# A change to a kernel

A Trainium2 kernel in Tile for eight cores. Each change is traced through the code before it is run; then its result is given, and at the end why.

## The reference

~~~python
import numpy as np
import jax
import jax.numpy as jnp
def _softmax(x, axis=-1):
    return jax.nn.softmax(x, axis=axis)
def _gelu(x):
    return jax.nn.gelu(x, approximate=True)
def _silu(x):
    return jax.nn.silu(x)
def _sigmoid(x):
    return jax.nn.sigmoid(x)
def _layernorm(x, axis=-1, eps=1e-5):
    m = jnp.mean(x, axis=axis, keepdims=True)
    v = jnp.var(x, axis=axis, keepdims=True)
    return (x - m) / jnp.sqrt(v + eps)
def _scatter_add(tgt, idx, src, axis=0):
    return tgt.at[idx].add(src)
def _segment_sum(src, seg, n):
    return jax.ops.segment_sum(src, seg, n)
kernel_name = 'mk_rec_standalone_d1_rec_724ae1'
def setup_float32(seed: int = 0):
    np.random.seed(seed)
    _w = jnp.asarray
    def _rec_inputs():
        import jax
        import jax.numpy as jnp
        _rk = jax.random.key(0)
        r_feature_emb = 7.22013e-05 + 1.00017 * jax.random.normal(jax.random.fold_in(_rk, 1), (4096, 32, 64), jnp.float32)
        return r_feature_emb
    r_feature_emb = _rec_inputs()
    def _L0_rec_setup():
        import jax, jax.numpy as jnp
        import numpy as np
        from itertools import combinations
        NUM_FIELDS = 32
        EMBED = 64
        PAIRS = np.array(list(combinations(range(NUM_FIELDS), 2)), dtype=np.int32)
        key = jax.random.key(0)
        k1, k2 = jax.random.split(key)
        feature_emb = jax.random.normal(k1, (4096, NUM_FIELDS, EMBED), dtype=jnp.float32)
        W = jax.random.normal(k2, (PAIRS.shape[0], EMBED, EMBED), dtype=jnp.float32) * (1.0 / np.sqrt(EMBED))
        return {'feature_emb': feature_emb, 'W': W}
    _L0_rec_all = _L0_rec_setup()
    _L0_rec_in = {k: v for k, v in _L0_rec_all.items() if k in ('W', )}
    del _L0_rec_all
    return {
        "r_feature_emb": r_feature_emb,
        "L0_rec_W": _L0_rec_in["W"],
    }
def reference_float32(r_feature_emb, L0_rec_W):
    import jax
    import jax.numpy as jnp
    def _L0_rec_ref(feature_emb, W):
        import jax, jax.numpy as jnp
        import numpy as np
        from itertools import combinations
        NUM_FIELDS = 32
        EMBED = 64
        PAIRS = np.array(list(combinations(range(NUM_FIELDS), 2)), dtype=np.int32)
        idx_i = jnp.asarray(PAIRS[:, 0])
        idx_j = jnp.asarray(PAIRS[:, 1])
        v_i = feature_emb[:, idx_i, :]
        v_j = feature_emb[:, idx_j, :]
        proj = jnp.einsum('bpe,pfe->bpf', v_i, W)
        return proj * v_j
    y = _L0_rec_ref(r_feature_emb, L0_rec_W)
    return y
_drawn_inputs = setup_float32
def setup_float32(seed=0):
    import zlib
    import numpy as np
    out = dict(_drawn_inputs(seed))
    spreads = {}
    factors = {}
    for name, (base, spread) in spreads.items():
        noise = np.random.default_rng([zlib.crc32(name.encode()), seed]).standard_normal(out[name].shape)
        drawn = base * np.exp(spread * noise) if base else spread * noise
        out[name] = jnp.asarray(drawn.astype(out[name].dtype))
    for name, factor in factors.items():
        out[name] = (out[name] * factor).astype(out[name].dtype)
    return out
def setup_inputs():
    return {k: jnp.asarray(v).astype(jnp.bfloat16) for k, v in setup_float32(0).items()}
def reference(**inputs):
    out = reference_float32(**{k: v.astype(jnp.float32) for k, v in inputs.items()})
    return jax.tree.map(lambda v: v.astype(jnp.bfloat16), out)
~~~

## The kernel

This version passes the check below.

~~~python
from contextlib import ExitStack
from concourse import bass, mybir
from concourse.libnrt import PhysicalAddress, get_dma_mask_from_physical, logical_to_physical_core_id
from concourse.masks import make_identity
NF = 32
E = 64
NP = 496
CP = 32
SUB = 8
HEAD = 2 * SUB
NT = 4
NB = 4
LAG = 2
GROUPS = [list(range(8))]
ARRIVAL = [(1, 2), (4, 5, 6), (3, 7)]
SEMS = len(ARRIVAL) + 2
BF = mybir.dt.bfloat16
F32 = mybir.dt.float32
ENG = mybir.EngineType
OFF = [i * (NF - 1) - i * (i - 1) // 2 for i in range(NF)]
def input_shard_spec():
    return {"r_feature_emb": (("core_a", "core_b", "hbm"), None, None)}
def segments(p0, p1):
    out = []
    for i in range(NF - 1):
        lo, hi = max(p0, OFF[i]), min(p1, OFF[i] + NF - 1 - i)
        if lo < hi:
            out.append((i, lo, hi, i + 1 + lo - OFF[i]))
    return out
def chip_cores(arm):
    me = arm.logical % 8
    return me, [logical_to_physical_core_id(arm.logical - me + r, arm.node_id_4) for r in range(8)]
def kernel(tc, ins, outs):
    nc = tc.nc
    x = ins["r_feature_emb"].rearrange("(t b) f e -> t b (f e)", b=128)
    w = ins["L0_rec_W"].rearrange("p f e -> (p f) e")
    out = outs[0].rearrange("(k t b) p f -> k t b (p f)", b=128, t=NT)
    chunks = [(0, HEAD)] + [(p, p + CP) for p in range(HEAD, NP, CP)]
    rounds = [(c, t) for c in range(len(chunks)) for t in range(NT)]
    with (
        tc.sbuf_pool(name="const", bufs=1) as const,
        tc.sbuf_pool(name="wt", bufs=2) as wt_pool,
        tc.sbuf_pool(name="xt", bufs=4) as xt_pool,
        tc.sbuf_pool(name="stage", bufs=6) as st_pool,
        tc.sbuf_pool(name="slots", bufs=1) as sl_pool,
        tc.psum_pool(name="pt", bufs=2) as pt_pool,
        tc.psum_pool(name="pm", bufs=3) as pm_pool,
        tc.manual_schedule(engines={ENG.SP, ENG.PE, ENG.Activation, ENG.DVE, ENG.Pool}),
        ExitStack() as stack,
    ):
        slots = [[None] + [sl_pool.tile([128, CP * E], BF, name=f"slot{b}_{p}") for p in range(1, 8)] for b in range(NB)]
        wns = [const.tile([128, (b - a) // SUB, 4, E], BF, name=f"wn{a}") for a, b in chunks]
        cc = stack.enter_context(
            tc.collective(
                replica_groups=GROUPS,
                shared_outs=[s[:] for sl in slots for s in sl[1:]] + [wn[:] for wn in wns[1:]],
                sems=SEMS * NB + 1,
                alternate_barrier_sems=True,
            )
        )
        early = cc.sems[SEMS * NB]
        landed = [cc.sems[SEMS * b : SEMS * b + len(ARRIVAL)] for b in range(NB)]
        credit = [cc.sems[SEMS * b + len(ARRIVAL)] for b in range(NB)]
        done = [cc.sems[SEMS * b + len(ARRIVAL) + 1] for b in range(NB)]
        warm = const.tile([128, 1], BF, name="warm")
        nc.vector.memset(warm[:], 0.0)
        nc.scalar.copy(warm[:], warm[:])
        ident = const.tile([128, 128], BF, name="ident")
        make_identity(nc, ident[:])
        xs = [const.tile([128, NF * E], BF, name=f"x{t}") for t in range(NT)]
        near = (HEAD + 1) * E
        first = (SUB + 1) * E
        def load_w(c, **kw):
            p0, p1 = chunks[c]
            src = w[p0 * E : p1 * E, :].rearrange("(u q s) e -> q u (s e)", q=128, s=4)
            nc.sync.dma_start(out=wns[c][:].rearrange("q u s e -> q u (s e)"), in_=src, **kw)
        def load_x(t, a, b, **kw):
            nc.sync.dma_start(out=xs[t][:, a:b], in_=x[t][:, a:b], **kw)
        load_w(0)
        load_x(0, 0, first)
        load_x(0, first, near)
        for t in range(1, NT):
            load_x(t, 0, near)
        pid = nc.sync.partition_id()
        root = pid == 0
        peer = pid != 0
        load_w(1, cond=peer)
        for t in range(NT):
            load_x(t, near, NF * E, cond=root)
        def flip_w(c, wt, u, m, copies):
            ps = pt_pool.tile([E, 8, 128], BF, name="ps")
            for k in range(m):
                for s in range(4):
                    nc.tensor.transpose(ps[:, 4 * k + s, :], wns[c][:, u + k, s, :], ident[:])
            for k in range(m):
                copies[k](
                    wt[:, (u + k) * 512 : (u + k + 1) * 512].rearrange("e (q s) -> e q s", s=4),
                    ps[:, 4 * k : 4 * k + 4, :].rearrange("e s q -> e q s"),
                )
        def flip_x(c, t):
            fields = [i for i, *_ in segments(*chunks[c])]
            ps = pt_pool.tile([E, 8, 128], BF, name="ps")
            xt = xt_pool.tile([E, 8, 128], BF, name="xt")
            for k, i in enumerate(fields):
                nc.tensor.transpose(ps[:, k, :], xs[t][:, i * E : (i + 1) * E], ident[:])
            nc.scalar.copy(xt[:, : len(fields), :], ps[:, : len(fields), :])
            return xt, fields[0]
        def project(c, xt, i0, wt, pm, h, b):
            p0, p1 = chunks[c]
            for i, lo, hi, j in segments(b, b + SUB):
                nc.tensor.matmul(
                    pm[:, (lo - h) * E : (hi - h) * E],
                    xt[:, i - i0, :],
                    wt[:, (lo - p0) * E : (hi - p0) * E],
                    start=True,
                    stop=True,
                )
        def scale(c, t, st, pm, h, a, b):
            p0, p1 = chunks[c]
            for i, lo, hi, j in segments(a, b):
                nc.vector.tensor_mul(
                    st[:, (lo - p0) * E : (hi - p0) * E],
                    pm[:, (lo - h) * E : (hi - h) * E],
                    xs[t][:, j * E : (j + hi - lo) * E],
                )
        def store(k, c, t, src, a, b):
            p0, p1 = chunks[c]
            nc.sync.dma_start(
                out=out[k, t][:, a * E : b * E], in_=src[:, (a - p0) * E : (b - p0) * E], cond=root
            )
        stages = []
        def loan(rnd):
            c = rnd // 2
            return (c, 1 + c % 2) if rnd % 2 == 0 and 2 <= c < len(chunks) else (None, None)
        def settle(rnd):
            lent, lender = loan(rnd)
            for arm in tc.SwitchCoreId([ENG.Pool], n=128):
                me, phys = chip_cores(arm)
                if me:
                    used = [stages[rnd][:]] + ([wns[lent][:]] if me == lender else [])
                    n = get_dma_mask_from_physical(arm.pa.phys, phys[0]).bit_count() * len(used)
                    cc.wait_inc(done[rnd % NB], n, acquire_for_writing=used, block_collective=True)
                elif rnd >= NB:
                    cc.wait_inc(done[rnd % NB], 7, block_collective=True)
        def lend_early():
            for arm in tc.SwitchCoreId([ENG.Pool], n=128):
                me, phys = chip_cores(arm)
                mask = get_dma_mask_from_physical(phys[1], phys[0])
                if me == 0:
                    cc.wait_entry_barrier(synchronizes=[])
                    cc.wait_inc(early, mask.bit_count(), acquire=[wns[1][:]])
                elif me == 1:
                    to = PhysicalAddress.from_phys(phys[0], node_id=arm.node_id_4)
                    cc.remote_dma(
                        wns[1][:], wns[1][:], remote_sem=early, pid=to.pnc, routing_id=to.rid, dma_engine_mask=mask
                    )
        def exchange(rnd):
            c, t = rounds[rnd]
            p0, p1 = chunks[c]
            cols = (p1 - p0) * E
            buf = rnd % NB
            sl = slots[buf]
            st = stages[rnd]
            lent, lender = loan(rnd)
            for arm in tc.SwitchCoreId([ENG.Pool], n=128):
                me, phys = chip_cores(arm)
                def path(r):
                    to = PhysicalAddress.from_phys(phys[r], node_id=arm.node_id_4)
                    return to, get_dma_mask_from_physical(arm.pa.phys, phys[r])
                to, mask = path(0 if me else 1)
                if me:
                    (group,) = [g for g, who in enumerate(ARRIVAL) if me in who]
                    how = dict(
                        remote_sem=landed[buf][group],
                        local_sem=done[buf],
                        dma_engine_mask=mask,
                        pid=to.pnc,
                        routing_id=to.rid,
                    )
                    if rnd >= NB:
                        cc.wait_inc(credit[buf], 1, block_collective=True)
                    cc.remote_dma(sl[me][:, :cols], st[:, :cols], **how)
                    if me == lender:
                        cc.remote_dma(wns[lent][:], wns[lent][:], **how)
                else:
                    if rnd >= NB:
                        signals, free = [], 0xFFFF
                        for p in range(1, 8):
                            to, mask = path(p)
                            bit = mask & free & -(mask & free)
                            free &= ~bit
                            signals.append(
                                bass.RemoteDMATransfer(
                                    srcs=[],
                                    dsts=[bass.Dst(None, rid=to.rid, pnc=to.pnc, write_sem=credit[buf].sem)],
                                    dma_engine_mask=bit,
                                )
                            )
                        nc.gpsimd.clobber_nop([nc.gpsimd.lower_ap(s[:]) for s in sl[1:]])
                        cc.remote_dma_fused(signals, local_sem=done[buf])
                    for g, who in enumerate(ARRIVAL):
                        n = sum(
                            get_dma_mask_from_physical(phys[p], phys[0]).bit_count() * (2 if p == lender else 1)
                            for p in who
                        )
                        got = [sl[p][:] for p in who] + ([wns[lent][:]] if lender in who else [])
                        cc.wait_inc(landed[buf][g], n, acquire=got)
        def drain(rnd, who):
            c, t = rounds[rnd]
            for p in who:
                store(p, c, t, slots[rnd % NB][p], *chunks[c])
        near_peers, side_peers, far_peers = ARRIVAL
        order = {1: [(0, near_peers)], 3: [(0, side_peers), (0, far_peers)] + [(1, who) for who in ARRIVAL]}
        for k in range(LAG, len(rounds)):
            order.setdefault(min(k + LAG, len(rounds) - 1), []).extend((k, who) for who in ARRIVAL)
        lend_early()
        wt = None
        for rnd, (c, t) in enumerate(rounds):
            p0, p1 = chunks[c]
            n = (p1 - p0) // SUB
            if rnd == 0:
                wt = wt_pool.tile([E, CP * E], BF, name="wt")
                flip_w(c, wt, 0, 1, [nc.vector.tensor_copy])
                flips = [flip_x(c, t)]
                flip_w(c, wt, 1, 1, [nc.scalar.copy])
            elif t == 0:
                wt = wt_pool.tile([E, CP * E], BF, name="wt")
                for u in range(0, n, 2):
                    flip_w(c, wt, u, 2, [nc.scalar.copy] * 2)
            if rnd + 1 < len(rounds):
                flips.append(flip_x(*rounds[rnd + 1]))
            xt, i0 = flips[rnd]
            st = st_pool.tile([128, CP * E], BF, name="st")
            stages.append(st)
            step = 2 * SUB if rnd else SUB
            for h in range(p0, p1, step):
                pm = pm_pool.tile([128, 2 * SUB * E], F32, name="pm")
                for b in range(h, h + step, SUB):
                    project(c, xt, i0, wt, pm, h, b)
                scale(c, t, st, pm, h, h, h + step)
                if rnd == 0:
                    store(0, c, t, st, h, h + step)
            if rnd:
                store(0, c, t, st, p0, p1)
            if rnd >= NB:
                settle(rnd - NB)
            exchange(rnd)
            if rnd == 1:
                for k in range(NT):
                    load_x(k, near, NF * E, cond=peer)
            if rnd + 2 < len(chunks):
                load_w(rnd + 2, cond=peer)
            for k, who in order.get(rnd, ()):
                drain(k, who)
        for k in range(len(rounds) - NB, len(rounds)):
            settle(k)
~~~

## The check

Each version is built for the chip and then run in the instruction-level simulator with its race detector on. The run must end, and the outputs must be finite and agree with the reference within bounds. A version can fail by a data race, a semaphore race, a deadlock, NaN or inf, wrong values, a read of memory that it has not written, or a refusal by the build. The simulator fills memory that was never written with NaN and refuses most reads of bytes that still belong to an earlier tile. Tile gives a tile its slot at its first write; tiles of one tag take their slots in the order in which the code first writes them, while other ready work may be reordered; a deadlock over slots is found when the kernel is built. The race detector takes semaphore waits and drains, with what follows from them, as order. Queue order serves between TensorE's matmuls and transposes, except in the row-tile case below; on another engine it does not order a compute instruction's write after an earlier compute instruction's read, whatever the distance. It also counts as data races, when nothing orders them, two engines on one PSUM bank and 32-partition quadrant, reads included; two matmuls from different row tiles of one tiling mode into one bank and quadrant; and two Pool instructions in which different Q7 cores both read or both write the same 16 partitions, the cores being counted from each operand's start partition. A wait on an engine's compute instruction covers its earlier compute instructions. Most reads of SBUF or PSUM bytes last written under another tensor's name are refused, padding included.

## Change 1, to the kernel above

~~~diff
--- before.py
+++ after.py
@@ -13,6 +13,9 @@
 LAG = 2
 GROUPS = [list(range(8))]
 ARRIVAL = [(1, 2), (4, 5, 6), (3, 7)]
+LENDER = 2
+EARLY_LENDER = 4
+BORROWERS = (0, 1)
 SEMS = len(ARRIVAL) + 2
 BF = mybir.dt.bfloat16
 F32 = mybir.dt.float32
@@ -84,7 +87,8 @@
         pid = nc.sync.partition_id()
         root = pid == 0
         peer = pid != 0
-        load_w(1, cond=peer)
+        reader = pid > BORROWERS[-1]
+        load_w(1, cond=reader)
         for t in range(NT):
             load_x(t, near, NF * E, cond=root)
         def flip_w(c, wt, u, m, copies):
@@ -131,29 +135,38 @@
         stages = []
         def loan(rnd):
             c = rnd // 2
-            return (c, 1 + c % 2) if rnd % 2 == 0 and 2 <= c < len(chunks) else (None, None)
+            return (c, LENDER) if rnd % 2 == 0 and 2 <= c < len(chunks) else (None, None)
         def settle(rnd):
             lent, lender = loan(rnd)
             for arm in tc.SwitchCoreId([ENG.Pool], n=128):
                 me, phys = chip_cores(arm)
                 if me:
-                    used = [stages[rnd][:]] + ([wns[lent][:]] if me == lender else [])
-                    n = get_dma_mask_from_physical(arm.pa.phys, phys[0]).bit_count() * len(used)
+                    used = [stages[rnd][:]]
+                    n = get_dma_mask_from_physical(arm.pa.phys, phys[0]).bit_count()
+                    if me == lender:
+                        used.append(wns[lent][:])
+                        n += sum(get_dma_mask_from_physical(arm.pa.phys, phys[q]).bit_count() for q in BORROWERS)
                     cc.wait_inc(done[rnd % NB], n, acquire_for_writing=used, block_collective=True)
                 elif rnd >= NB:
                     cc.wait_inc(done[rnd % NB], 7, block_collective=True)
         def lend_early():
             for arm in tc.SwitchCoreId([ENG.Pool], n=128):
                 me, phys = chip_cores(arm)
-                mask = get_dma_mask_from_physical(phys[1], phys[0])
-                if me == 0:
+                if me in BORROWERS:
+                    mask = get_dma_mask_from_physical(phys[EARLY_LENDER], phys[me])
                     cc.wait_entry_barrier(synchronizes=[])
                     cc.wait_inc(early, mask.bit_count(), acquire=[wns[1][:]])
-                elif me == 1:
-                    to = PhysicalAddress.from_phys(phys[0], node_id=arm.node_id_4)
-                    cc.remote_dma(
-                        wns[1][:], wns[1][:], remote_sem=early, pid=to.pnc, routing_id=to.rid, dma_engine_mask=mask
-                    )
+                elif me == EARLY_LENDER:
+                    for q in BORROWERS:
+                        to = PhysicalAddress.from_phys(phys[q], node_id=arm.node_id_4)
+                        cc.remote_dma(
+                            wns[1][:],
+                            wns[1][:],
+                            remote_sem=early,
+                            pid=to.pnc,
+                            routing_id=to.rid,
+                            dma_engine_mask=get_dma_mask_from_physical(arm.pa.phys, phys[q]),
+                        )
         def exchange(rnd):
             c, t = rounds[rnd]
             p0, p1 = chunks[c]
@@ -170,18 +183,32 @@
                 to, mask = path(0 if me else 1)
                 if me:
                     (group,) = [g for g, who in enumerate(ARRIVAL) if me in who]
-                    how = dict(
+                    if rnd >= NB:
+                        cc.wait_inc(credit[buf], 1, block_collective=True)
+                    cc.remote_dma(
+                        sl[me][:, :cols],
+                        st[:, :cols],
                         remote_sem=landed[buf][group],
                         local_sem=done[buf],
                         dma_engine_mask=mask,
                         pid=to.pnc,
                         routing_id=to.rid,
                     )
-                    if rnd >= NB:
-                        cc.wait_inc(credit[buf], 1, block_collective=True)
-                    cc.remote_dma(sl[me][:, :cols], st[:, :cols], **how)
                     if me == lender:
-                        cc.remote_dma(wns[lent][:], wns[lent][:], **how)
+                        for q in BORROWERS:
+                            to, mask = path(q)
+                            cc.remote_dma(
+                                wns[lent][:],
+                                wns[lent][:],
+                                remote_sem=landed[buf][group],
+                                local_sem=done[buf],
+                                dma_engine_mask=mask,
+                                pid=to.pnc,
+                                routing_id=to.rid,
+                            )
+                    elif me in BORROWERS and lender:
+                        n = get_dma_mask_from_physical(phys[lender], phys[me]).bit_count()
+                        cc.wait_inc(landed[buf][group], n, acquire=[wns[lent][:]])
                 else:
                     if rnd >= NB:
                         signals, free = [], 0xFFFF
@@ -232,15 +259,15 @@
             xt, i0 = flips[rnd]
             st = st_pool.tile([128, CP * E], BF, name="st")
             stages.append(st)
-            step = 2 * SUB if rnd else SUB
+            step = 2 * SUB if rnd > 1 else SUB
             for h in range(p0, p1, step):
                 pm = pm_pool.tile([128, 2 * SUB * E], F32, name="pm")
                 for b in range(h, h + step, SUB):
                     project(c, xt, i0, wt, pm, h, b)
                 scale(c, t, st, pm, h, h, h + step)
-                if rnd == 0:
+                if rnd < 2:
                     store(0, c, t, st, h, h + step)
-            if rnd:
+            if rnd > 1:
                 store(0, c, t, st, p0, p1)
             if rnd >= NB:
                 settle(rnd - NB)
@@ -249,7 +276,7 @@
                 for k in range(NT):
                     load_x(k, near, NF * E, cond=peer)
             if rnd + 2 < len(chunks):
-                load_w(rnd + 2, cond=peer)
+                load_w(rnd + 2, cond=reader)
             for k, who in order.get(rnd, ()):
                 drain(k, who)
         for k in range(len(rounds) - NB, len(rounds)):
~~~

### Trace

1. The hunks, in order.
   - Constants: `LENDER = 2`, `EARLY_LENDER = 4`, `BORROWERS = (0, 1)`.
   - `reader = pid > BORROWERS[-1]` replaces `peer` on `load_w(1)`, so core 1 no longer loads `wns[1]`, and core 0 still does not.
   - `loan` always names core 2. `settle` changes the `done` count of the lender.
   - `lend_early`: core 4 sends `wns[1]` to cores 0 and 1 on `early`, and both wait.
   - `exchange`: core 2 sends `wns[lent]` twice, and core 1 gains a wait on `landed[buf][0]`.
   - Round 1 now works in steps of 8 pairs: two `pm` tiles and two stores.
   - The later `load_w(rnd + 2)` also takes `cond=reader`.

2. Who writes `wns` on core 1? There are 16 chunks: `(0,16)` and fifteen of 32 pairs, so `c` runs 0..15.
   - Chunk 0 comes from the unconditional `load_w(0)`.
   - Chunk 1 comes from `lend_early`.
   - Chunks 2..15 come from `loan(rnd)`, which is non-empty for even `rnd` with `2 <= rnd // 2 < 16`, that is rounds 4, 6, ..., 30.
   - Every chunk therefore has one writer on core 1. Core 0 gets the same set, as before.
   - The first read of chunk `c` is `flip_w` at round `4c`, and its loan is taken at round `2c`: chunk 2 at 4 against 8, chunk 15 at 30 against 60. Chunk 1 is acquired before round 0 and read at round 4.
   - Both waits carry `acquire=[wns[...][:]]`, so the transposes have a local writer to follow. No unwritten read appears.

3. Has the lender its own copy in time? Core 2 is a reader. `load_w(rnd + 2)` in round 0 loads chunk 2, and in round 13 chunk 15, while the lends happen in rounds 4 and 30. Core 4 satisfies `pid > 1` and loads chunk 1 before `lend_early()`. The remote DMA names `wns[...]` as its source, so it depends on that load.

4. Do the `early` counts agree? Core 4 sends with `get_dma_mask_from_physical(arm.pa.phys, phys[q])`. The borrower counts `get_dma_mask_from_physical(phys[EARLY_LENDER], phys[me])`, the same pair in the same direction. Each core's own `early` gets one transfer.
   - Core 1 now calls `cc.wait_entry_barrier(synchronizes=[])` and later sends data into core 0's slots. Is that transfer left unguarded? The barrier wait stands earlier on the same Pool stream, and the slots on core 0 have no earlier user.
   - Before the change core 1 lent and core 0 alone waited explicitly. A core that calls the barrier and later issues remote transfers already exists in core 0, with its `remote_dma_fused`.

5. Counts at core 0 in round 4. `landed[0][0]` receives core 1's stage, core 2's stage and core 2's loan. The wait computes `* (2 if p == lender else 1)` over `(1, 2)`: mask(1→0) + 2·mask(2→0). Core 2 issues one stage transfer and a loan with `q = 0`, both on mask(2→0), group 0. They agree, and `got` includes `wns[lent][:]`.

6. Counts at core 1. Its `landed[buf][0]` receives only the loan with `q = 1`. Core 2 signals its own `group`, which is 0, and core 1 waits on its own `group`, also 0, because `(1, 2)` is one entry. `n` is mask(2→1). In loan rounds core 1 matches `elif me in BORROWERS and lender`; in other rounds `lender` is `None` and the wait is absent, as is the send.

7. Could the loan of round 8 meet core 1's wait of round 4? Both use `landed[0][0]`, since loans sit in buffers 0 and 2 alternately. Core 0's round-4 receipt of core 1's stage does not prove the wait finished, because core 1 sends its stage first and waits after. Tracing further:
   - Core 1's round-5 `remote_dma` stands after its round-4 wait on Pool.
   - Core 0's Pool waits for that round-5 arrival in `exchange(5)`.
   - Core 0 sends the round-8 credits in `exchange(8)`, after `exchange(5)`.
   - Core 2 waits `credit[0]` in round 8 before either send.

   The new wait lacks `block_collective=True`, but it is a wait in the Pool arm, and Pool is in `manual_schedule`, so the written order holds. The chain is made of waits and what follows from them. Round 6 to 10 on buffer 2 runs likewise through round 7. The question closes on the credit wait.

8. `done` at the lender. Round 4 issues mask(2→0) for the stage, then mask(2→0) and mask(2→1) for the loans. `settle(4)`, called in round 8, waits mask(2→0) plus the sum over `BORROWERS`: the same total. Round 5 has no loan and waits one mask. Round 30 is settled in round 34, and the tail settles 60..63, which have no loan. For core 1, `n` is only its stage, right since it no longer lends. Core 0's 7 is untouched.

9. Can the new wait close a cycle? Core 1 in round 4 waits for core 2's round-4 loan. That needs core 2's credit from core 0's round 4, which needs core 0 to have passed rounds 0..3 and its slot drains. Core 1 sent those stages earlier, and its round-4 stage precedes the wait. In round `r` every dependency goes to round `r` sends that do not need core 1, or to earlier rounds. At the start, core 1's Pool waits on core 4, which waits only for entry and its own load. No cycle forms.

10. Name reuse in `exchange`: `to, mask = path(q)` overwrites the pair only after the stage transfer was issued with `path(0)`. `mask` in `lend_early` is now set inside the borrower arm and not used elsewhere. `pid > BORROWERS[-1]` is an ordering comparison beside the existing `pid == 0` and `pid != 0`. Register comparisons with `<` are an ordinary condition form.

11. Round 1: `p0, p1 = 0, 16`, `step = 8`, so `h` is 0, then 8. Each `pm` takes one `project` of 8 pairs: 512 fp32 columns, exactly one 2 KiB bank, which is the output limit the Trainium skill gives on its PSUM page.
   - Matmuls use `start=True` on pieces that nothing accumulates onto.
   - The tile stays two banks; three of them plus two one-bank `ps` tiles make 8 banks, unchanged. The additional first write rotates through the 3 `pm` slots after `scale` has read the older ones.
   - `scale` writes `st` columns 0..512, then 512..1024. The two stores read just those halves, and `exchange(1)` sends `:1024` after both.
   - The `xs[1]` columns reach 17·64 = `near`, loaded before. Rounds 2 and up keep step 16 and one store, so each range is stored once.

12. Do remote writes collide with local accesses on core 1? Each `wns` chunk from 1 on is its own tile in a `bufs=1` pool, is listed in `shared_outs`, and on core 1 is never loaded by SP now that `reader` is false there. Core 2's source is never rewritten. Each destination is written once, so no reuse hazard exists.

13. Weighing. No fault was followed to a failure. The riskiest new access is core 2's write into core 1's `wns[lent]`, with its increment on `landed[buf][0]`. It is closed by `cc.wait_inc(landed[buf][group], n, acquire=[wns[lent][:]])` for the data, and by `cc.wait_inc(credit[buf], 1, block_collective=True)` through core 1's next-round stage for the semaphore. What remains uncertain is the collective helpers' own treatment of the barrier and of the new core pairs 4→1 and 2→1. The forecast is that the version passes.

Verdict before the run: it passes the check (chance of passing: 79 in 100).

### Result

The version failed with a semaphore race.

~~~text
concourse.bass_interp.WorkerRaceCondition: Worker process crashed during simulation: 2 (exit code 1)
Worker 2 raised bass_rust.SemaphoreRace: core 2 (I-1190) increments semaphore 101:collective_0_88 from 32 to 48 and is ordered neither after SP (I-87265)'s wait for it >= 32 nor after Pool (I-31705) (incremented it to 32), which that wait counted: on hardware it may land first and be what that wait saw instead.
~~~

## Trying a fix

Core 2 raises a semaphore from 32 to 48 unordered against SP's wait for 32 and Pool's increment to 32. This is likely `landed[0][0]` on core 1. There core 0's round-0 total is padded by Pool at the join, and SP's `cond=root` drains wait for it. Core 1 sends stage 0 before that join, so core 0's drain and core 2's round-4 credit do not cover the pad. The change's loan to `q = 1` on `landed[buf][group]` set it off. Step 7 also takes a non-blocking `cc.wait_inc` for a hold on Pool. The repair needs a semaphore nobody pads on core 1, one per loan buffer, and a blocking wait before core 1's stage, so the buffer's next credit follows it. Blocking alone would leave the pad unordered.

~~~diff
--- before.py
+++ after.py
@@ -58,9 +58,10 @@
                 replica_groups=GROUPS,
                 shared_outs=[s[:] for sl in slots for s in sl[1:]] + [wn[:] for wn in wns[1:]],
-                sems=SEMS * NB + 1,
+                sems=SEMS * NB + 3,
                 alternate_barrier_sems=True,
             )
         )
         early = cc.sems[SEMS * NB]
+        loaned = [cc.sems[SEMS * NB + 1 + b] for b in range(2)]
         landed = [cc.sems[SEMS * b : SEMS * b + len(ARRIVAL)] for b in range(NB)]
         credit = [cc.sems[SEMS * b + len(ARRIVAL)] for b in range(NB)]
@@ -186,4 +187,7 @@
                     if rnd >= NB:
                         cc.wait_inc(credit[buf], 1, block_collective=True)
+                    if me in BORROWERS and lender:
+                        n = get_dma_mask_from_physical(phys[lender], phys[me]).bit_count()
+                        cc.wait_inc(loaned[buf // 2], n, acquire=[wns[lent][:]], block_collective=True)
                     cc.remote_dma(
                         sl[me][:, :cols],
@@ -201,5 +205,5 @@
                                 wns[lent][:],
                                 wns[lent][:],
-                                remote_sem=landed[buf][group],
+                                remote_sem=loaned[buf // 2] if q else landed[buf][group],
                                 local_sem=done[buf],
                                 dma_engine_mask=mask,
@@ -207,7 +211,4 @@
                                 routing_id=to.rid,
                             )
-                    elif me in BORROWERS and lender:
-                        n = get_dma_mask_from_physical(phys[lender], phys[me]).bit_count()
-                        cc.wait_inc(landed[buf][group], n, acquire=[wns[lent][:]])
                 else:
                     if rnd >= NB:
~~~

On core 1 `loaned` now gains only core 2's counts, since no other arm announces more. Round 8's loan follows its credit, core 0's drain of round 4, core 1's round-4 stage and the blocking wait before it; buffer 2 runs likewise. Core 2's loan never needs core 1's stage of the same round, so no cycle appears. Risks are the two further semaphores, padding on the other cores, and a second fault in the early loan that the first one hid. Chance of passing: 80 in 100.

The patched version passed the check.

The pass confirms the patch as a whole: it cures the fault, by a `loaned` semaphore that gets no padding on core 1 and a blocking wait that orders its reuse; no hunk was tested alone, and the patched version was not run on a chip. Given up is an overlap: in even rounds 4 to 30 core 1's stage is issued only after core 2's loan has arrived.

## Why change 1 failed

The deciding rule is the message's: an increment from another core that a `>=` wait did not count must follow that wait or the increments it counted. Before the change peers got no remote count on `landed`, only their own Pool's padding.

The loan's 16 alone cannot meet the wait for 32, and early satisfaction would release only stores that `cond=root` disables on core 1. On a chip this pair would do no harm; only the checker objects.

The trace in hindsight. Step 7 went wrong: "The new wait lacks `block_collective=True`, but it is a wait in the Pool arm, and Pool is in `manual_schedule`, so the written order holds." Without that argument the call itself does not hold Pool; the users of the acquired buffers wait. "Core 0's Pool waits for that round-5 arrival" is false for the same reason, and so is step 9's picture of core 1's Pool held by its wait for core 4. Step 9's conclusion that no cycle forms still holds. Step 13 repeats the error where it closes the semaphore by the credit wait "through core 1's next-round stage".

Step 6 said core 1's semaphore "receives only the loan". It never counted the padding from core 0's announcements, which begin in round 0. Setting core 0's `cc.wait_inc(landed[buf][g], n, acquire=got)` beside core 1's silent arm, then the `drain` after the join, would have shown it. Step 7 tested only one loan against the next on the same buffer, never a loan against the padding.

Step 10's remark on register comparisons cited nothing, but it holds: the patched version keeps `pid > BORROWERS[-1]`. The counts in steps 4, 5 and 8 stand.

To carry over. When a remote transfer newly signals a core on a semaphore that another arm already announces, count the padding the join adds on that core, and check that the sender is ordered after that padding or after the waits that counted it; either is enough. A `cc.wait_inc` on one of `cc.sems` without `block_collective=True` does not itself hold Pool.
